# A change to a kernel

A Trainium2 kernel in Tile. Each change is traced through the code before it is run; then its result is given, and at the end why.

## The inputs

From the reference program:

~~~python
kernel_name = 'mk_adaln_d1_jaxref_r4_555c22'
~~~

The reference program's inputs, by name, type and shape:

~~~text
L0_attn_x: float32 [4, 512, 512]
L0_attn_Wq: float32 [512, 2048]
L0_attn_bq: float32 [2048]
L0_attn_Wk: float32 [512, 2048]
L0_attn_bk: float32 [2048]
L0_attn_Wv: float32 [512, 2048]
L0_attn_bv: float32 [2048]
L0_attn_Wo: float32 [2048, 512]
L0_attn_bo: float32 [512]
L0_ffn_gate_weight: float32 [8, 512]
L0_ffn_w_gate: float32 [8, 352, 512]
L0_ffn_w_up: float32 [8, 352, 512]
L0_ffn_w_down: float32 [8, 512, 352]
L0_ffn_sw_gate: float32 [704, 512]
L0_ffn_sw_up: float32 [704, 512]
L0_ffn_sw_down: float32 [512, 704]
L0_c: float32 [4, 512]
L0_wmod: float32 [512, 3072]
~~~

## The kernel

This version passes the check below. Parts that the changes do not touch are left out, as marked.

~~~python
from contextlib import ExitStack
import concourse.bass as bass
import concourse.tile as tile
from concourse import mybir
from concourse._compat import with_exitstack
from concourse.masks import make_causal_mask, make_identity
F32 = mybir.dt.float32
AF = mybir.ActivationFunctionType
ALU = mybir.AluOpType
AX = mybir.AxisListType
PSUM = bass.MemoryType.PSUM
P = 128
B, S, D = 4, 512, 512
H, DH = 16, 128
NE, F, NSH = 8, 352, 2
NC = D // P
NTB = S // P
GH = 4
NG = H // GH
# ... lines 20 to 27 left out
TOPK = 2
# ... lines 29 to 35 left out
SA, CA, GA, SB, CB, GB = range(6)
# ... lines 37 to 55 left out
):
# ... lines 57 to 59 left out
    const = ctx.enter_context(tc.tile_pool(name="const", bufs=1))
    psum = ctx.enter_context(tc.tile_pool(name="psum", bufs=2, space=PSUM))
    small = ctx.enter_context(tc.tile_pool(name="small", bufs=4))
    work = ctx.enter_context(tc.tile_pool(name="work", bufs=2))
    banks = ExitStack()
    attention = True
    psum2 = banks.enter_context(tc.tile_pool(name="psum2", bufs=1, space=PSUM))
    def bank(tag, name):
        if tag in ("ps", "pt"):
            return psum.tile([P, 512], F32, tag=tag, name=name)
        bufs = {"w": 3, "po": 1}.get(tag) if attention else 2
        return psum2.tile([P, 512], F32, tag=tag, bufs=bufs, name=name)
# ... lines 72 to 77 left out
    before = const.tile([P, P], F32, name="before")
    nc.gpsimd.affine_select(
# ... lines 80 to 82 left out
        fill=0.0,
# ... lines 84 to 87 left out
    rank = const.tile([P, NE], F32, name="rank")
    slot0 = const.tile([P, NE], F32, name="slot0")
    full = const.tile([P, B * NTB], F32, name="full")
    ltri = const.tile([P, NE, NE], F32, name="ltri")
    tileno = const.tile([P, NT], F32, name="tileno")
    nc.gpsimd.memset(ltri, 0.0)
    for e in range(NE):
        nc.gpsimd.memset(rank[:, e : e + 1], float(NE - e))
# ... lines 96 to 103 left out
    dram = ctx.enter_context(tc.tile_pool(name="dram", bufs=1, space=bass.MemoryType.DRAM))
    xs = dram.tile([NROW, D], F32, name="xs")
    ys = dram.tile([NT * P, D], F32, name="ys")
    cT = const.tile([P, NC, B], F32, name="cT")
    nc.sync.dma_start(out=cT, in_=cond)
    bqT = const.tile([P, H], F32, name="bqT")
    bkT = const.tile([P, H], F32, name="bkT")
    bvT = const.tile([P, H], F32, name="bvT")
    gwT = const.tile([P, NC, NE], F32, name="gwT")
    mod = const.tile([P, 2, NC, B], F32, name="mod")
    hots = [const.tile([P, B * NTB, NE], F32, name=f"hots_{k}") for k in range(TOPK)]
    cw = [const.tile([P, B * NTB], F32, name=f"cw_{k}") for k in range(TOPK)]
    slots = [const.tile([P, B * NTB], I32, name=f"slots_{k}") for k in range(TOPK)]
# ... lines 117 to 133 stand in the diff
        )
        return wm
    def modulate(sec, wm):
        pm = bank("ps", f"pm_{sec}")[:B, :]
        for c in range(NC):
            nc.tensor.matmul(
                pm, lhsT=cs[:, c, :], rhs=wm[:, c, :], start=(c == 0), stop=(c == NC - 1)
            )
        row = work.tile([B, D], F32, tag="gy", name=f"row_{sec}")
        if sec in (CA, CB):
            nc.vector.tensor_scalar_add(row, pm, 1.0)
        elif sec in (SA, SB):
            nc.vector.tensor_copy(row, pm)
        else:
            sgn = work.tile([B, D], F32, tag="gy", name=f"sgn_{sec}")
            nc.vector.tensor_scalar(sgn, pm, 0.0, 2.0, op0=ALU.is_ge, op1=ALU.mult)
# ... lines 150 to 154 left out
        if sec in (SA, CA):
            pt = bank("pt", f"pmt_{sec}")
            for c in range(NC):
                nc.tensor.transpose(
                    pt[:, c * B : (c + 1) * B], row[:, c * P : (c + 1) * P], ident[:B, :B]
                )
            nc.vector.tensor_copy(
                mod[:, sec].rearrange("p c b -> p (c b)"), pt[:, : NC * B]
            )
        else:
            nc.sync.dma_start(out=mod_rows[sec], in_=row)
    def spread(dst, sec, b=None):
        if b is None:
            src = mod_rows[sec].unsqueeze(0).to_broadcast([P, B, D])
        else:
            src = mod_rows[sec, b : b + 1, :].to_broadcast([P, D])
        nc.sync.dma_start(out=dst, in_=src)
    right = ExitStack()
# ... lines 173 to 192 stand in the diff
                op1=ALU.mult,
            )
        return xh
    def turned_block(b, n, xh, c):
        pt = bank("pt", f"pln_{n}_{b}_{c}")
        for t in range(NTB):
            nc.tensor.transpose(
# ... lines 200 to 217 stand in the diff
            for k in range(2)
        ]
        spread(rows[0], CB, b)
        spread(rows[1], SB, b)
        for t in range(NTB):
            nc.vector.tensor_mul(xh[:, t, :], xh[:, t, :], rows[0])
            nc.gpsimd.tensor_add(xh[:, t, :], xh[:, t, :], rows[1])
    def bc(a):
        return a.unsqueeze(2).to_broadcast([P, NTB, NE])
    def route(b, xh):
        def t8(tag):
# ... lines 229 to 254 stand in the diff
        nc.vector.tensor_reduce(red, sc, AX.X, ALU.add)
        nc.vector.reciprocal(red, red)
        nc.vector.tensor_tensor(sc, sc, bc(red), ALU.mult)
        blks = slice(b * NTB, (b + 1) * NTB)
        def top(k):
            best, first = t1(f"m{k}"), t1(f"f{k}")
            hot = hots[k][:, blks, :]
            nc.vector.tensor_reduce(best, sc, AX.X, ALU.max)
            nc.vector.tensor_tensor(hot, sc, bc(best), ALU.is_equal)
            nc.vector.tensor_tensor(
                hot, hot, rank.unsqueeze(1).to_broadcast([P, NTB, NE]), ALU.mult
            )
            nc.vector.tensor_reduce(first, hot, AX.X, ALU.max)
            nc.vector.tensor_tensor(hot, hot, bc(first), ALU.is_equal)
            return best, hot
        m1, hot1 = top(0)
        nc.vector.scalar_tensor_tensor(
            sc, hot1, -2.0, sc, op0=ALU.mult, op1=ALU.add
        )
        m2, hot2 = top(1)
        den = t1("den")
        nc.vector.tensor_add(den, m1, m2)
        nc.vector.tensor_scalar_add(den, den, 1e-20)
        nc.vector.reciprocal(den, den)
        nc.vector.tensor_mul(cw[0][:, blks], m1, den)
        nc.vector.tensor_mul(cw[1][:, blks], m2, den)
        yield
        hit = t8("hit")
# ... lines 283 to 286 left out
        pr = bank("pt", f"prk_{b}")[:, : NTB * NE]
# ... lines 288 to 297 left out
        nc.vector.tensor_tensor(
            at[:, blks, :],
            pr.rearrange("p (t e) -> p t e", e=NE),
            slot0.unsqueeze(1).to_broadcast([P, NTB, NE]),
            ALU.add,
        )
        for k, hot in ((0, hot1), (1, hot2)):
            mine, slot = t8("mine"), t1("slot")
            nc.vector.tensor_mul(mine, hot, at[:, blks, :])
            nc.vector.tensor_reduce(slot, mine, AX.X, ALU.add)
# ... lines 308 to 320 left out
    def plan_tiles(shp):
# ... lines 322 to 329 left out
        count = t("count", NE)
# ... lines 331 to 335 left out
        tiles = t("tiles", NE)
        nc.vector.tensor_reduce(tiles, begun, AX.X, ALU.add)
        upto = t("upto", NE, NE)
        nc.vector.tensor_tensor(upto, ltri, over(tiles, NE), ALU.mult)
        ends = t("ends", NE)
        nc.vector.tensor_reduce(ends, upto, AX.X, ALU.add)
        past = t("past", NT, NE)
        nc.vector.tensor_tensor(past, each(tileno, NE), over(ends, NT), ALU.is_ge)
        which = t("which", NT)
        nc.vector.tensor_reduce(which, past, AX.X, ALU.add)
        nc.vector.tensor_scalar_min(which, which, float(NE - 1))
        expert_of = t("expert_of", NT, dt=I32)
        nc.vector.tensor_copy(expert_of, which)
        step = t("step", NE)
        nc.vector.tensor_scalar(
            step, tiles, float(-P), float(CAP), op0=ALU.mult, op1=ALU.add
        )
        nc.vector.tensor_tensor(past, past, over(step, NT), ALU.mult)
        nc.vector.tensor_reduce(which, past, AX.X, ALU.add)
        nc.vector.scalar_tensor_tensor(
            which, tileno, float(P), which, op0=ALU.mult, op1=ALU.add
# ... lines 357 to 359 left out
        move = t("move", NE)
        nc.vector.tensor_sub(move, ends, tiles)
        nc.vector.scalar_tensor_tensor(
            move, move, float(P), slot0, op0=ALU.mult, op1=ALU.subtract
# ... lines 364 to 366 left out
        for k in range(TOPK):
            mine, row, found = t("mine", B * NTB, NE), t("row", B * NTB), t(f"rows{k}", B * NTB, dt=I32)
            nc.vector.tensor_mul(mine, hots[k], at)
            nc.vector.tensor_reduce(row, mine, AX.X, ALU.add)
            nc.vector.tensor_copy(found, row)
            rows.append(found)
# ... lines 373 to 379 left out
    def sums_of_b(eng, w):
        eng.tensor_sub(w[:, 4], w[:, 3], w[:, 1])
        eng.tensor_sub(w[:, 1], w[:, 1], w[:, 0])
        eng.tensor_sub(w[:, 5], w[:, 3], w[:, 1])
        eng.tensor_sub(w[:, 6], w[:, 5], w[:, 2])
    att = left.enter_context(tc.tile_pool(name="att", bufs=2))
    wts = right.enter_context(tc.tile_pool(name="wts", bufs=2, side="right"))
    def seven(name, n, mm, take):
        def product(k):
            w = bank("w", f"w{k}_{name}")[:, :n]
            mm(k - 1, w)
            return w
        def tmp(k):
            return att.tile(
                [P, S], F32, tag=k, bufs=2 if k == "u4" else 1, name=f"{k}_{name}"
# ... lines 395 to 407 stand in the diff
    def load_wq(j):
        w = wts.tile([P, 7, 2, DH], F32, tag="wq", name="wq")
        nc.sync.dma_start(out=w[:, :4].rearrange("p q c n -> p (q c n)"), in_=wq[j])
        sums_of_a(nc.gpsimd, w)
        return w
    def load_wk(i):
        w = wts.tile([P, 7, 2, DH], F32, tag="wk", name="wk")
        nc.sync.dma_start(out=w[:, :4].rearrange("p q c n -> p (q c n)"), in_=wk[i])
        sums_of_a(nc.gpsimd, w)
        return w
    def load_wv(g):
        w = wts.tile([P, 7, 2, 2 * DH], F32, tag="wv", bufs=1, name="wv")
# ... lines 420 to 422 left out
    def load_wo(b, g):
        w = att.tile([P, 2, 7, HW], F32, tag="wo", bufs=1, name=f"wo_{b}_{g}")
        nc.sync.dma_start(
            out=w[:, :, :4, :].rearrange("p h q n -> p h (q n)"),
            in_=wo[g].rearrange("p (h q) -> p h q", h=2),
        )
        nc.gpsimd.tensor_mul(
            w[:, :, :4, :].rearrange("p h (k s) n -> p h k (s n)", k=2),
            w[:, :, :4, :].rearrange("p h (k s) n -> p h k (s n)", k=2),
            ga_bc[b].unsqueeze(1).unsqueeze(1).to_broadcast([P, 2, 2, D]),
        )
        sums_of_b(nc.gpsimd, w.rearrange("p h q n -> p q h n"))
        return w
    def project_q(b, j, w, qT):
        def mm(i, dst):
            sa, sb_ = PROD[i]
            for c in range(2):
                nc.tensor.matmul(
                    dst,
                    lhsT=w[:, sa, c, :],
                    rhs=h7[b][:, sb_, c, :],
                    start=c == 0,
                    stop=c == 1,
                )
# ... lines 447 to 458 stand in the diff
            {
                "p1": lambda o, p: nc.scalar.activation(o, p, AF.Identity, bias=bias),
                "u2": lambda o, p, u: nc.vector.tensor_add(o, p, u),
# ... lines 462 to 476 stand in the diff
                for c in range(2):
                    nc.tensor.matmul(
                        dst[:, q * HW : (q + 1) * HW],
                        lhsT=ws2[q][:, sa, c, :],
                        rhs=h7[b][:, sb_, c, :],
                        start=q == 0 and c == 0,
                        stop=q == 1 and c == 1,
                    )
        def out(r, s):
            return kT[:, :, r, s * HW : (s + 1) * HW]
        def by_pair(a):
            return a.rearrange("p (q n) -> p q n", q=2)
        def biased(o, p, biases, scale=1.0):
            for q in range(2):
                nc.scalar.activation(
                    o[:, q], p[:, q], AF.Identity, bias=biases[q], scale=scale
                )
        def add(o, p, u, scale=qscale):
            nc.vector.scalar_tensor_tensor(
                o, by_pair(p), scale, by_pair(u), op0=ALU.mult, op1=ALU.add
            )
# ... lines 498 to 512 stand in the diff
            {
                "p1": lambda o, p: biased(by_pair(o), by_pair(p), bias, qscale),
                "u2": lambda o, p, u: add(by_pair(o), p, u),
                "u3": u3,
                "p5": lambda o, p: nc.scalar.mul(o, p, qscale),
                "22": lambda p5, u3: nc.gpsimd.tensor_add(
# ... lines 519 to 529 stand in the diff
        def mm(k, dst):
            sa, sb_ = PROD[k]
            for t2 in range(2):
                for c in range(2):
                    nc.tensor.matmul(
                        dst[:, t2 * HW : (t2 + 1) * HW],
                        lhsT=h7[b][:, sb_, c, t2 * P : (t2 + 1) * P],
                        rhs=w[:, sa, c, :],
# ... lines 538 to 550 stand in the diff
            {
                "p1": lambda o, p: nc.scalar.copy(o, p),
                "u2": lambda o, p, u: nc.vector.tensor_add(o, p, u),
                "u3": lambda o, p, u: nc.vector.tensor_add(o, p, u),
                "p5": lambda o, p: nc.scalar.copy(o, p),
                "22": lambda p5, u3: nc.gpsimd.tensor_add(
# ... lines 557 to 564 stand in the diff
        def mm(k, dst):
            sa, sb_ = PROD[k]
            for t2 in range(2):
                for hp in range(2):
                    nc.tensor.matmul(
                        dst[:, t2 * HW : (t2 + 1) * HW],
                        lhsT=oSs[hp][:, sa, t2 * P : (t2 + 1) * P],
                        rhs=w[:, hp, sb_, :],
                        start=t2 == 0 and hp == 0,
                        stop=t2 == 1 and hp == 1,
                    )
        def into(r, s):
            return xres[b][:, 2 * r : 2 * r + 2, s * HW : (s + 1) * HW]
# ... lines 578 to 584 stand in the diff
            nc.vector.tensor_sub(into(1, 0), into(1, 0), halves(p))
            add(nc.gpsimd, 1, 0, u3)
# ... lines 587 to 593 stand in the diff
            {
                "p1": lambda o, p: nc.scalar.copy(o, p),
                "u2": lambda o, p, u: nc.vector.tensor_add(o, p, u),
                "u3": lambda o, p, u: nc.vector.tensor_add(o, p, u),
                "p5": lambda o, p: nc.scalar.copy(o, p),
                "22": lambda p5, u3: add(nc.gpsimd, 1, 1, p5, u3),
                "21": less,
                "11": first,
                "12": last,
            },
# ... lines 604 to 611 stand in the diff
            ps = bank("ps", f"ps_{name}_{i}")
            q0 = h * S + i * P
            nc.tensor.matmul(
                ps[:, :n],
                lhsT=qT[:, q0 : q0 + P],
                rhs=kT[:, u // 2, u % 2, :n],
                start=True,
                stop=True,
            )
# ... lines 621 to 638 stand in the diff
            pt = bank("pt", f"ppt_{name}_{js[0]}")
            at = 0
            for j in js:
                for i in range(j, NTB):
                    nc.tensor.transpose(
                        pt[:, at : at + P],
                        prob[:, QO[i] + j * P : QO[i] + (j + 1) * P],
                        ident,
# ... lines 647 to 661 stand in the diff
            )
        nc.scalar.activation(
            oS[:, u % 2 : 4 : 2, :],
            po.rearrange("p (s n) -> p s n", s=2),
            AF.Identity,
            bias=bvT[:, h : h + 1],
# ... lines 668 to 676 stand in the diff
    wq_t = [load_wq(0), load_wq(1)]
    wv_t = [load_wv(0)]
# ... lines 679 to 690 stand in the diff
        gbo = work.tile([P, D], F32, tag="gy", name=f"gbo_{b}")
        nc.gpsimd.tensor_mul(gbo, bo_bc, ga_bc[b])
# ... lines 693 to 776 stand in the diff
                        with_bias(0)
                        wos[0] = load_wo(0, 0)
                    if mods:
# ... lines 780 to 793 stand in the diff
                        out=xs[k * n * P : (k + 1) * n * P, :].rearrange(
                            "(p n) (c w) -> p (n c) w", p=P, w=P
                        ),
                        in_=nothing.unsqueeze(1).to_broadcast([P, n * NC, P]),
                    )
            if G == NGB - 1:
                right.close()
# ... lines 801 to 808 stand in the diff
    attention = False
    psum2 = banks.enter_context(tc.tile_pool(name="psum3", bufs=2, space=PSUM))
    gb_bc = moe.tile([P, B, D], F32, tag="gb_bc", bufs=1, name="gb_bc")
    sgu = ws.rearrange("p (w c f) -> p w c f", w=2, c=NC)
    sdn = moe.tile([P, len(SCH), D], F32, tag="sdn", bufs=1, name="sdn")
    def shared_hidden(b, k):
        f0, fn = SCH[k]
        pg = bank("pj", f"pga_{b}_{k}")
        pu = bank("ps", f"pup_{b}_{k}")
        for w, ps in enumerate((pg, pu)):
            for c in range(NC):
                nc.tensor.matmul(
                    ps[:fn, :],
                    lhsT=sgu[:, w, c, f0 : f0 + fn],
                    rhs=h2s[b][:, c, :],
                    start=(c == 0),
                    stop=(c == NC - 1),
                )
        sg = moe.tile([P, S], F32, tag="sg", name=f"sg_{b}_{k}")
        nc.scalar.activation(sg[:fn, :], pg[:fn, :], AF.Silu)
        hid = moe.tile([P, S], F32, tag="hid", bufs=len(SCH) + 1, name=f"hid_{b}_{k}")
        nc.vector.tensor_mul(hid[:fn, :], sg[:fn, :], pu[:fn, :])
        return hid
    def shared_down(b, hids):
        for t in range(NTB):
            pd = bank("po", f"pd_{b}_{t}")
            for k, (_, fn) in enumerate(SCH):
# ... lines 836 to 843 left out
            sy = work.tile([P, D], F32, tag="gy", name=f"sy_{bt}")
            nc.vector.tensor_mul(sy, pd, gb_bc[:, b, :])
            nc.gpsimd.tensor_add(xres[b][:, t, :], xres[b][:, t, :], sy)
            if b >= half:
                finish(bt)
    wgu = [moe.tile([P, EGU], F32, tag=f"wgu{j}", bufs=1, name=f"wgu{j}") for j in range(2)]
    wdn = [moe.tile([P, EW - EGU], F32, tag=f"wdn{j}", bufs=1, name=f"wdn{j}") for j in range(2)]
# ... lines 851 to 857 left out
    def load_in(i):
        expert[i] = e = nc.sync.value_load(
            expert_of[0:1, i : i + 1], min_val=0, max_val=NE - 1
# ... lines 861 to 878 left out
    def tile_in(i, xt):
        pt = bank("pt", f"pxt_{i}")
# ... lines 881 to 890 left out
        for k, ps in enumerate((pg, pu)):
# ... lines 892 to 905 left out
    def tile_turn(i, ht):
        pt = bank("pt", f"pht_{i}")
# ... lines 908 to 913 left out
        nc.scalar.copy(hT_t[:96, 2, :], pt[:96, 2 * P : 3 * P])
        return hT_t
    def tile_down(i, hT_t):
        py = bank("po", f"pyt_{i}")
        for k, (_, fn) in enumerate(FCH):
            nc.tensor.matmul(
                py,
                lhsT=hT_t[:fn, k, :],
                rhs=wdn[i % 2][:fn, k * D : (k + 1) * D],
# ... lines 923 to 925 left out
        yt = moe.tile([P, D], F32, tag="yt", name=f"yt_{i}")
        nc.scalar.copy(yt, py)
# ... lines 928 to 930 left out
    half = B // 2
    def finish(bt):
        b, t = divmod(bt, NTB)
        nc.sync.dma_start(out=out[b, t * P : (t + 1) * P, :], in_=xres[b][:, t, :])
    y_sb = []
    def fetch(n, bt):
        if not y_sb:
            y_sb.append(work.tile([P, 2, TOPK, D], F32, tag="xh", bufs=1, name="y_sb"))
# ... lines 939 to 946 left out
    def combine(n, bt):
        b, t = divmod(bt, NTB)
        y1, y2 = (y_sb[0][:, n % 2, k, :] for k in range(TOPK))
        nc.vector.tensor_scalar_mul(y1, y1, cw[0][:, bt : bt + 1])
        nc.vector.scalar_tensor_tensor(
            y2, y2, cw[1][:, bt : bt + 1], y1, op0=ALU.mult, op1=ALU.add
        )
        nc.vector.tensor_mul(y2, y2, gb_bc[:, b, :])
        nc.gpsimd.tensor_add(xres[b][:, t, :], xres[b][:, t, :], y2)
        if b < half:
            finish(bt)
    with tc.manual_schedule(engines={ENG.PE, ENG.DVE, ENG.Activation, ENG.SP}):
        def load_h2(b):
            h2s[b] = moe.tile([P, NC, S], F32, tag="h2", bufs=2, name=f"h2s_{b}")
            nc.sync.dma_start(out=h2s[b].rearrange("p c s -> p (c s)"), in_=h2[b])
        load_h2(0)
        nc.sync.dma_start(
            out=sdn.rearrange("p k d -> p (k d)"), in_=wshr[:, 2 * NC * FS :]
# ... lines 965 to 971 stand in the diff
        first, rest = steps[: len(steps) // 2], steps[len(steps) // 2 :]
        hids = {b: [] for b in range(B)}
        def shared(b, k):
            hids[b].append(shared_hidden(b, k))
            if k == 0 and b % half > 0:
                shared_down(b - 1, hids.pop(b - 1))
        for n, step in enumerate(first):
            shared(*step)
            if n == 0:
                xh = normed(B - 1, 2)
                by_rows(B - 1, xh)
            elif n == 2:
# ... lines 984 to 995 stand in the diff
                load_down(1)
            elif n == 10:
                xts = {0: load_rows(0), 1: load_rows(1)}
        shared_down(half - 1, hids.pop(half - 1))
        turned = {0: tile_in(0, xts.pop(0))}
        flat, made = {}, {}
        for i in range(NT + 1):
            if i < NT:
                ht = tile_hidden(i, turned.pop(i))
# ... lines 1005 to 1007 left out
                if i + 1 < NT:
                    turned[i + 1] = tile_in(i + 1, xts.pop(i + 1))
            if i >= 1:
                yt = tile_down(i - 1, flat.pop(i - 1))
# ... lines 1012 to 1017 left out
        for n, step in enumerate(rest):
# ... lines 1019 to 1021 left out
            elif n <= len(order) // 2:
# ... lines 1023 to 1026 left out
            shared(*step)
        shared_down(B - 1, hids.pop(B - 1))
# ... lines 1029 to 1031 left out
def kernel(**inputs):
    import numpy as np
    import concourse.bacc as bacc
    from concourse.bass_utils import run_bass_kernel_spmd
    a = {k.removeprefix("L0_"): np.asarray(v) for k, v in inputs.items()}
    def per_head(v):
        return v.reshape(H, DH).T
# ... lines 1039 to 1044 left out
    def chunked(w):
        return w.T.reshape(NC, P, w.shape[0]).transpose(1, 0, 2)
# ... lines 1047 to 1091 left out
    for name, v in given.items():
        v = np.ascontiguousarray(v)
        arrays[f"in_{name}_dram"] = v
        args.append(
            nc.dram_tensor(
# ... lines 1097 to 1099 left out
    args.append(nc.dram_tensor("out_0_dram", (B, S, D), F32, kind="ExternalOutput").ap())
# ... lines 1101 to 1104 left out
~~~

## The check

Each version is built for the chip and then run in the instruction-level simulator with its race detector on. The run must end, and the outputs must be finite and agree with the reference within bounds. A version can fail by a data race, a semaphore race, a deadlock, NaN or inf, wrong values, a read of memory that it has not written, or a refusal by the build. The simulator fills memory that was never written with NaN and refuses most reads of bytes that still belong to an earlier tile. Tile gives a tile its slot at its first write; tiles of one tag take their slots in the order in which the code first writes them, while other ready work may be reordered; a deadlock over slots is found when the kernel is built.

## Change 1, to the kernel above

~~~diff
--- before.py
+++ after.py
@@ -117,17 +117,14 @@
     at = const.tile([P, B * NTB, NE], F32, name="at")
     seen = const.tile([P, B * NTB + 1, NE], F32, name="seen")
     nc.gpsimd.memset(seen[:, 0, :], 0.0)
-    xr = dram.tile([B // 2, P, NTB * D], F32, name="xr")
+    xr = dram.tile([B - 1, P, NTB * D], F32, name="xr")
     h2 = dram.tile([B, P, NC * S], F32, name="h2")
     xres = {}
-    def load_x(b):
-        xres[b] = work.tile([P, NTB, D], F32, tag="xres", name=f"xres_{b}")
-        nc.sync.dma_start(out=xres[b], in_=x[b].rearrange("(t p) d -> p t d", p=P))
     mod_rows = dram.tile([6, B, D], F32, name="mod_rows")
     cs = small.tile([P, NC, B], F32, tag="cs", bufs=1, name="cs")
     nc.scalar.activation(cs, cT, AF.Silu)
     def load_wmod(pool, tag, sec):
-        wm = pool.tile([P, NC, D], F32, tag=tag, bufs=3 if tag == "qT" else 1, name=f"wm_{sec}")
+        wm = pool.tile([P, NC, D], F32, tag=tag, bufs=2 if tag == "kT" else 1, name=f"wm_{sec}")
         nc.sync.dma_start(
             out=wm,
             in_=wmod[:, sec * D : (sec + 1) * D].rearrange("(c p) n -> p c n", p=P),
@@ -173,20 +170,24 @@
     left = ExitStack()
     h2s = {}
     def normed(b, n):
+        if n == 1:
+            src = xh = late["first"]
+        else:
+            src = xres[b]
+            xh = work.tile([P, NTB, D], F32, tag="xh", bufs=1, name=f"xh_{n}_{b}")
         mv = small.tile([P, NTB, 2], F32, tag="mv", name=f"mv_{n}_{b}")
         for t in range(NTB):
             st = small.tile([P, 6], F32, tag="st", name=f"st_{n}_{b}_{t}")
-            nc.vector.bn_stats(st, xres[b][:, t, :])
+            nc.vector.bn_stats(st, src[:, t, :])
             nc.vector.bn_aggr(mv[:, t, :], st)
         rstd = small.tile([P, NTB], F32, tag="rstd", name=f"rstd_{n}_{b}")
         nc.vector.tensor_scalar_add(rstd, mv[:, :, 1], EPS)
         nc.vector.reciprocal(rstd, rstd)
         nc.scalar.activation(rstd, rstd, AF.Sqrt)
-        xh = work.tile([P, NTB, D], F32, tag="xh", bufs=1, name=f"xh_{n}_{b}")
         for t in range(NTB):
             nc.vector.tensor_scalar(
                 xh[:, t, :],
-                xres[b][:, t, :],
+                src[:, t, :],
                 mv[:, t, 0:1],
                 rstd[:, t : t + 1],
                 op0=ALU.subtract,
@@ -200,18 +201,17 @@
                 pt[:, t * P : (t + 1) * P], xh[:, t, c * P : (c + 1) * P], ident
             )
         return pt
-    def turn(b, xh, dst):
-        for c in range(NC):
-            pt = turned_block(b, 1, xh, c)
-            kh, c2 = divmod(c, 2)
-            nc.vector.tensor_scalar(
-                dst[:, 2 * kh : 2 * kh + 2, c2, :],
-                pt.rearrange("p (s w) -> p s w", s=2),
-                mod[:, CA, c, b : b + 1],
-                mod[:, SA, c, b : b + 1],
-                op0=ALU.mult,
-                op1=ALU.add,
-            )
+    def turn(b, c, xh, dst):
+        pt = turned_block(b, 1, xh, c)
+        kh, c2 = divmod(c, 2)
+        nc.vector.tensor_scalar(
+            dst[:, 2 * kh : 2 * kh + 2, c2, :],
+            pt.rearrange("p (s w) -> p s w", s=2),
+            mod[:, CA, c, b : b + 1],
+            mod[:, SA, c, b : b + 1],
+            op0=ALU.mult,
+            op1=ALU.add,
+        )
     def by_rows(b, xh):
         rows = [
             work.tile([P, D], F32, tag=f"rows{k}", bufs=1, name=f"rows{k}_{b}")
@@ -229,26 +229,36 @@
             return small.tile([P, NTB, NE], F32, tag=tag, bufs=2, name=f"{tag}_{b}")
         def t1(tag):
             return small.tile([P, NTB], F32, tag=tag, bufs=2, name=f"{tag}_{b}")
-        pl = bank("ps", f"prt_{b}")[:, : NTB * NE].rearrange("p (t e) -> p t e", e=NE)
+        sc, red = t8("sc"), t1("red")
+        hTs = {}
+        def logits(c):
+            pl = bank("w" if attention else "po", f"prt_{b}_{c}")[:, : NTB * NE]
+            for t in range(NTB):
+                nc.tensor.matmul(
+                    pl[:, t * NE : (t + 1) * NE],
+                    lhsT=hTs[c][:, t * P : (t + 1) * P],
+                    rhs=gwT[:, c, :],
+                    start=(t == 0),
+                    stop=(t == NTB - 1),
+                )
+            pl = pl.rearrange("p (t e) -> p t e", e=NE)
+            if c == 0:
+                nc.vector.tensor_copy(sc, pl)
+            else:
+                nc.vector.tensor_add(sc, sc, pl)
         for c in range(NC):
             pt = turned_block(b, 2, xh, c)
             if b + 1 < B:
-                hT = work.tile([P, S], F32, tag="gy", name=f"hT_{b}_{c}")
+                hTs[c] = work.tile([P, S], F32, tag="gy", name=f"hT_{b}_{c}")
             else:
-                hT = h2s[b][:, c, :]
-            nc.scalar.copy(hT, pt)
+                hTs[c] = h2s[b][:, c, :]
+            nc.scalar.copy(hTs[c], pt)
             if b + 1 < B:
-                nc.sync.dma_start(out=h2[b, :, c * S : (c + 1) * S], in_=hT)
-            for t in range(NTB):
-                nc.tensor.matmul(
-                    pl[:, t, :],
-                    lhsT=hT[:, t * P : (t + 1) * P],
-                    rhs=gwT[:, c, :],
-                    start=(c == 0 and t == 0),
-                    stop=(c == NC - 1 and t == NTB - 1),
-                )
-        sc, red = t8("sc"), t1("red")
-        nc.vector.tensor_copy(sc, pl)
+                nc.sync.dma_start(out=h2[b, :, c * S : (c + 1) * S], in_=hTs[c])
+            if c > 0:
+                logits(c - 1)
+            yield
+        logits(NC - 1)
         nc.vector.tensor_reduce(red, sc, AX.X, ALU.max)
         nc.vector.tensor_tensor(sc, sc, bc(red), ALU.subtract)
         nc.scalar.activation(sc, sc, AF.Exp)
@@ -395,13 +405,25 @@
             )[:, :n]
         p1, u2, u3, p5 = (tmp(k) for k in ("p1", "u2", "u3", "p5"))
         take["p1"](p1, product(1))
+        yield
         take["u2"](u2, product(6), p1)
+        yield
         take["u3"](u3, product(7), u2)
-        take["p5"](p5, product(5))
-        take["22"](p5, u3)
+        yield
+        w5 = product(5)
+        if "p5" in take:
+            take["p5"](p5, w5)
+        take["22"](p5 if "p5" in take else w5, u3)
+        u4 = None
+        if "u4" in take:
+            u4 = tmp("u4")
+            take["u4"](u4, p5 if "p5" in take else w5, u2)
+        yield
         take["21"](product(4), u3)
+        yield
         take["11"](product(2), p1)
-        take["12"](product(3), p5, u2, tmp)
+        yield
+        take["12"](product(3), *((p5, u2) if u4 is None else (u4,)))
     sbk = const.tile([P, H], F32, name="sbk")
     dbk = const.tile([P, H // 2], F32, name="dbk")
     dbq = const.tile([P, H // 2], F32, name="dbq")
@@ -447,12 +469,8 @@
         tokens = qT.rearrange("p (t j) -> p t j", j=H)
         def out(r, s):
             return tokens[:, s * HW : (s + 1) * HW, j + r * (H // 2)]
-        def last(p, p5, u2, tmp):
-            u4 = tmp("u4")
-            nc.gpsimd.tensor_add(u4, p5, u2)
-            nc.vector.tensor_add(out(0, 1), p, u4)
         bias, d = bqT[:, j : j + 1], dbq[:, j : j + 1]
-        seven(
+        yield from seven(
             f"q_{b}_{j}",
             HW,
             mm,
@@ -462,15 +480,14 @@
                 "u3": lambda o, p, u: nc.vector.scalar_tensor_tensor(
                     o, p, d, u, op0=ALU.add, op1=ALU.add
                 ),
-                "p5": lambda o, p: nc.scalar.copy(o, p),
-                "22": lambda p5, u3: nc.gpsimd.tensor_add(out(1, 1), p5, u3),
+                "22": lambda p, u3: nc.vector.tensor_add(out(1, 1), p, u3),
+                "u4": lambda o, p, u2: nc.vector.tensor_add(o, p, u2),
                 "21": lambda p, u3: nc.vector.tensor_sub(out(1, 0), u3, p),
                 "11": lambda p, p1: nc.vector.tensor_add(out(0, 0), p, p1),
-                "12": last,
+                "12": lambda p, u4: nc.vector.tensor_add(out(0, 1), p, u4),
             },
         )
-    def project_k(b, g, ws2):
-        kT = att.tile([P, 2, 2, S], F32, tag="kT", bufs=1, name=f"kT_{b}_{g}")
+    def project_k(b, g, ws2, kT):
         def mm(k, dst):
             sa, sb_ = PROD[k]
             for q in range(2):
@@ -498,15 +515,11 @@
         i = g * 2
         bias = [sbk[:, 2 * k : 2 * k + 1] for k in (i, i + 1)]
         d = [dbk[:, k : k + 1] for k in (i, i + 1)]
-        def last(p, p5, u2, tmp):
-            u4 = tmp("u4")
-            nc.gpsimd.tensor_add(u4, p5, u2)
-            add(out(0, 1), p, u4)
         def u3(o, p, u):
             ub = att.tile([P, S], F32, tag="u4", bufs=2, name=f"u4_{b}_{g}")
             biased(by_pair(ub), by_pair(u), d)
             add(by_pair(o), p, ub)
-        seven(
+        yield from seven(
             f"k_{b}_{g}",
             S,
             mm,
@@ -519,11 +532,11 @@
                     out(1, 1), by_pair(p5), by_pair(u3)
                 ),
                 "21": lambda p, u3: add(out(1, 0), p, u3, -qscale),
+                "u4": lambda o, p5, u2: nc.gpsimd.tensor_add(o, p5, u2),
                 "11": lambda p, p1: add(out(0, 0), p, p1),
-                "12": last,
+                "12": lambda p, u4: add(out(0, 1), p, u4),
             },
         )
-        return kT
     def halves(a):
         return a.rearrange("p (t n) -> p t n", t=2)
     def project_v(b, g, w, v):
@@ -538,13 +551,9 @@
                         start=t2 == 0 and c == 0,
                         stop=t2 == 1 and c == 1,
                     )
-        def last(p, p5, u2, tmp):
-            u4 = tmp("u4")
-            nc.gpsimd.tensor_add(u4, p5, u2)
-            nc.vector.tensor_add(out(0, 1), halves(p), halves(u4))
         def out(r, s):
             return v[:, 2 * s : 2 * s + 2, r * HW : (r + 1) * HW]
-        seven(
+        yield from seven(
             f"v_{b}_{g}",
             S,
             mm,
@@ -557,8 +566,9 @@
                     out(1, 1), halves(p5), halves(u3)
                 ),
                 "21": lambda p, u3: nc.vector.tensor_sub(out(1, 0), halves(u3), halves(p)),
+                "u4": lambda o, p5, u2: nc.gpsimd.tensor_add(o, p5, u2),
                 "11": lambda p, p1: nc.vector.tensor_add(out(0, 0), halves(p), halves(p1)),
-                "12": last,
+                "12": lambda p, u4: nc.vector.tensor_add(out(0, 1), halves(p), halves(u4)),
             },
         )
     def project_out(b, g, oSs, w):
@@ -578,7 +588,7 @@
         def add(eng, r, s, *terms):
             for t in terms:
                 eng.tensor_add(into(r, s), into(r, s), halves(t))
-        def last(p, p5, u2, tmp):
+        def last(p, p5, u2):
             add(nc.vector, 0, 1, p)
             add(nc.gpsimd, 0, 1, p5, u2)
         def less(p, u3):
@@ -587,7 +597,7 @@
         def first(p, p1):
             add(nc.vector, 0, 0, p)
             add(nc.gpsimd, 0, 0, p1)
-        seven(
+        yield from seven(
             f"o_{b}_{g}",
             S,
             mm,
@@ -604,8 +614,7 @@
         )
     QO = [i * (i + 1) // 2 * P for i in range(NTB)]
     KO = [0, 512, 896, 1152]
-    def scores(name, u, h, qT, kT):
-        prob = att.tile([P, 10 * P], F32, tag="prob", name=f"prob_{name}")
+    def scores(name, u, h, qT, kT, prob):
         rsum = small.tile([P, NTB], F32, tag="rsum", name=f"rsum_{name}")
         for i in range(NTB):
             n = (i + 1) * P
@@ -621,18 +630,17 @@
             nc.vector.tensor_add(ps[:, n - P : n], ps[:, n - P : n], cmask)
             nmax = small.tile([P, 1], F32, tag="nmax", name=f"nmax_{name}_{i}")
             nc.vector.tensor_reduce(nmax, ps[:, :n], AX.X, ALU.max, negate=True)
+            blk = prob[:, QO[i] : QO[i] + n]
             nc.scalar.activation(
-                prob[:, QO[i] : QO[i] + n],
-                ps[:, :n],
-                AF.Exp,
-                bias=nmax,
-                accum_out=rsum[:, i : i + 1],
-            )
-        nc.vector.reciprocal(rsum, rsum)
-        for i in range(NTB):
-            blk = prob[:, QO[i] : QO[i] + (i + 1) * P]
-            nc.vector.tensor_scalar_mul(blk, blk, rsum[:, i : i + 1])
-        return prob
+                blk, ps[:, :n], AF.Exp, bias=nmax, accum_out=rsum[:, i : i + 1]
+            )
+            if i + 1 == NTB:
+                nc.vector.reciprocal(rsum, rsum)
+                for k in range(NTB):
+                    blk = prob[:, QO[k] : QO[k] + (k + 1) * P]
+                    nc.scalar.mul(blk, blk, rsum[:, k : k + 1])
+            else:
+                yield
     def attend(name, u, h, prob, v, oS):
         probT = att.tile([P, 10 * P], F32, tag="probT", bufs=1, name=f"probT_{name}")
         for js in ((0,), (1,), (2, 3)):
@@ -647,15 +655,16 @@
                     )
                     at += P
             dst = probT[:, KO[js[0]] : KO[js[0]] + at]
-            if js[0] == 0:
+            if js[0] != 1:
                 nc.vector.tensor_copy(dst, pt[:, :at])
             else:
                 nc.scalar.copy(dst, pt[:, :at])
+            yield
         po = bank("po", f"po_{name}")
         for j in range(NTB):
             nc.tensor.matmul(
                 po[:, j * P :],
-                lhsT=v[:, j, u * DH : (u + 1) * DH],
+                lhsT=v()[:, j, u * DH : (u + 1) * DH],
                 rhs=probT[:, KO[j] : KO[j] + (NTB - j) * P],
                 start=(j == 0),
                 stop=(j == NTB - 1),
@@ -668,9 +677,18 @@
         )
         if u % 2 == 1:
             sums_of_a(nc.gpsimd, oS)
-    wm = load_wmod(work, "xh", SA)
-    load_x(0)
-    wm2 = load_wmod(att, "v", CA)
+    h7, ga_bc, late = {}, {}, {}
+    def load_first(b):
+        late["first"] = work.tile([P, NTB, D], F32, tag="xh", bufs=1, name=f"xh_1_{b}")
+        nc.sync.dma_start(
+            out=late["first"], in_=x[b].rearrange("(t p) d -> p t d", p=P)
+        )
+    def load_x(b):
+        xres[b] = work.tile([P, NTB, D], F32, tag="xres", bufs=1, name=f"xres_{b}")
+        nc.sync.dma_start(out=xres[b], in_=x[b].rearrange("(t p) d -> p t d", p=P))
+    wm = load_wmod(att, "v", SA)
+    load_first(0)
+    wm2 = load_wmod(att, "kT", CA)
     for dst, src in ((bqT, bq), (bkT, bk), (bvT, bv), (gwT, router)):
         nc.sync.dma_start(out=dst, in_=src)
     wk_t = [load_wk(0), load_wk(1)]
@@ -679,12 +697,15 @@
     nc.vector.tensor_scalar_mul(sbk, bkT, qscale)
     nc.vector.tensor_sub(dbk, sbk[:, 1:H:2], sbk[:, 0:H:2])
     nc.vector.tensor_sub(dbq, bqT[:, H // 2 :], bqT[:, : H // 2])
-    h7, ga_bc = {}, {}
     bo_bc = const.tile([P, D], F32, name="bo_bc")
-    def quadrants(b, xh):
+    def quadrants(b):
         h7[b] = att.tile([P, 7, 2, HW], F32, tag="h7", bufs=1, name=f"h7_{b}")
-        turn(b, xh, h7[b])
-        sums_of_b(nc.vector, h7[b])
+        for c in range(NC):
+            turn(b, c, late["first"], h7[b])
+            if c == NC - 1:
+                sums_of_b(nc.vector, h7[b])
+            else:
+                yield
     def with_bias(b):
         ga_bc[b] = att.tile([P, D], F32, tag="ga_bc", bufs=1, name=f"ga_bc_{b}")
         spread(ga_bc[b], GA, b)
@@ -693,84 +714,125 @@
         for t in range(NTB):
             nc.gpsimd.tensor_add(xres[b][:, t, :], xres[b][:, t, :], gbo)
     NGB = B * NG
-    vs, oSs, wos = {}, {}, {}
+    kTs, vs, oSs, wos, qTs = {}, {}, {}, {}, {}
     def next_k(G):
         b, g = divmod(G, NG)
-        kT = project_k(b, g, [wk_t.pop(0), wk_t.pop(0)])
+        kTs[G] = att.tile([P, 2, 2, S], F32, tag="kT", name=f"kT_{b}_{g}")
+        yield from project_k(b, g, [wk_t.pop(0), wk_t.pop(0)], kTs[G])
         if G + 1 < NGB:
             wk_t.extend(load_wk(2 * ((g + 1) % NG) + q) for q in range(2))
-        return kT
-    def next_q(b, j, qT):
-        project_q(b, j, wq_t.pop(0), qT)
+    def next_q(b, j):
+        if j == 0:
+            qTs[b] = att.tile([P, H * S], F32, tag="qT", bufs=1, name=f"qT_{b}")
+        yield from project_q(b, j, wq_t.pop(0), qTs[b])
         if j + 2 < H // 2 or b + 1 < B:
             wq_t.append(load_wq((j + 2) % (H // 2)))
+    def queries(b):
+        return in_order(*(next_q(b, j) for j in range(H // 2)))
     def next_v(G):
         b, g = divmod(G, NG)
         vs[G] = att.tile([P, NTB, GH * DH], F32, tag="v", bufs=1, name=f"v_{G}")
-        project_v(b, g, wv_t.pop(0), vs[G])
+        yield from project_v(b, g, wv_t.pop(0), vs[G])
         if G + 1 < NGB:
             wv_t.append(load_wv((g + 1) % NG))
     def next_o(G):
-        project_out(*divmod(G, NG), oSs.pop(G), wos.pop(G))
-        if G + 1 < NGB:
+        yield from project_out(*divmod(G, NG), oSs.pop(G), wos.pop(G))
+        if (G + 1) % NG:
             wos[G + 1] = load_wo(*divmod(G + 1, NG))
+    def first_half(G, u, prob):
+        b, g = divmod(G, NG)
+        yield from scores(f"{G}_{u}", u, g * GH + u, qTs[b], kTs[G], prob)
     def second_half(G, u, prob):
         if u % 2 == 0:
             oSs.setdefault(G, []).append(
                 att.tile([P, 7, HW], F32, tag="oS", name=f"oS_{G}_{u}")
             )
         h = G % NG * GH + u
-        attend(f"{G}_{u}", u, h, prob, vs[G], oSs[G][-1])
-    def queries(b):
-        return att.tile([P, H * S], F32, tag="qT", bufs=1, name=f"qT_{b}")
-    late = {}
-    def second_norm(b, step):
-        if step == 0:
-            late["xh"] = normed(b, 2)
-            by_rows(b, late["xh"])
-            if b < B // 2:
-                nc.sync.dma_start(out=xr[b], in_=xres[b].rearrange("p t d -> p (t d)"))
-        elif step == 1:
-            late["routing"] = route(b, late["xh"])
-            next(late["routing"])
-        else:
-            next(late["routing"])
+        yield from attend(f"{G}_{u}", u, h, prob, lambda: vs[G], oSs[G][-1])
+    def second_norm(b):
+        xh = normed(b, 2)
+        by_rows(b, xh)
+        if b < B - 1:
+            nc.sync.dma_start(out=xr[b], in_=xres[b].rearrange("p t d -> p (t d)"))
+        yield
+        yield from route(b, xh)
+    def by_turns(*gens):
+        gens = list(gens)
+        while gens:
+            for gen in list(gens):
+                if next(gen, gens) is gens:
+                    gens.remove(gen)
+                yield
+    def in_order(*gens):
+        for gen in gens:
+            while next(gen, gens) is not gens:
+                yield
+            yield
+    def weave(main, n, fill, count):
+        done = 0
+        for k in range(n):
+            next(main, None)
+            while done * n < count * (k + 1):
+                done += 1
+                next(fill, None)
+    def drain(gen):
+        for _ in gen:
+            pass
+    SEVEN = 7
     with tc.manual_schedule(engines={ENG.PE}):
         modulate(SA, wm)
         modulate(CA, wm2)
-        quadrants(0, normed(0, 1))
+        normed(0, 1)
+        drain(quadrants(0))
+        load_x(0)
         nc.sync.dma_start(out=bo_bc, in_=bo.to_broadcast([P, D]))
-        kT = next_k(0)
-        qT = queries(0)
-        for j in range(H // 2):
-            next_q(0, j, qT)
+        drain(next_k(0))
+        weave(queries(0), 8 * SEVEN, next_v(0), SEVEN)
         mods = [GA, SB, CB, GB]
         wm = load_wmod(work, "xh", mods[0])
         pending = None
+        fill = iter(())
         for G in range(NGB):
             b, g = divmod(G, NG)
             for u in range(GH):
-                prob = scores(f"{G}_{u}", u, g * GH + u, qT, kT)
-                if u == 1 and g > 0:
-                    next_o(G - 1)
-                elif u == 3 and G + 1 < NGB:
-                    if g + 1 == NG:
-                        qT_next = queries(b + 1)
-                    kT = next_k(G + 1)
+                prob = att.tile([P, 10 * P], F32, tag="prob", name=f"prob_{G}_{u}")
+                parts = [first_half(G, u, prob)]
                 if pending is not None:
-                    second_half(*pending)
+                    parts.append(second_half(*pending))
                 pending = (G, u, prob)
+                count = 0
                 if u == 0:
-                    next_v(G)
+                    fill = keys = next_k(G + 1) if g < 3 else iter(())
+                    count = 2
+                elif u == 1 and g > 0:
+                    fill = in_order(next_v(G), next_o(G - 1))
+                    count = 2 * SEVEN
+                elif u == 2 and g == 3 and b + 1 < B:
+                    fill = in_order(quadrants(b + 1), next_k(G + 1))
+                    count = NC
+                elif u == 2 and 0 < g < 3:
+                    fill = keys
+                    count = 2
+                else:
+                    count = 3 if g < 3 else SEVEN
+                if g == 0 and b > 0 and u < 3:
+                    if u == 0:
+                        late["second"] = second_norm(b - 1)
+                        next(late["second"])
+                    elif u == 1:
+                        fill = by_turns(fill, late["second"])
+                        count = 5
+                    else:
+                        count = 9
+                main = by_turns(*parts)
+                weave(main, 4 * len(parts), fill, count)
+                if u == 3 or (u == 1 and g > 0):
+                    drain(fill)
+                    fill = iter(())
                 if g == 3 and u == 3 and b + 1 < B:
-                    qT = qT_next
-                    for j in range(H // 2):
-                        if j == 2:
-                            second_half(*pending)
-                            pending = None
-                        elif j == 4:
-                            next_o(G)
-                        next_q(b + 1, j, qT)
+                    long = in_order(second_half(*pending), next_o(G), next_v(G + 1))
+                    weave(queries(b + 1), 8 * SEVEN, long, 4 + 2 * SEVEN)
+                    pending = None
                 if mods:
                     modulate(mods[0], wm)
                     if mods.pop(0) == GA:
@@ -780,14 +842,13 @@
                         wm = load_wmod(work, "xh", mods[0])
                 if b + 1 < B:
                     if (g, u) == (1, 2):
-                        load_x(b + 1)
-                    elif (g, u) == (2, 0):
-                        late["first"] = normed(b + 1, 1)
-                    elif (g, u) == (3, 1):
-                        quadrants(b + 1, late["first"])
-                        with_bias(b + 1)
-                if b > 0 and g == 0 and u < 3:
-                    second_norm(b - 1, u)
+                        load_first(b + 1)
+                    elif (g, u) == (2, 1):
+                        normed(b + 1, 1)
+                if b > 0 and (g, u) == (0, 3):
+                    load_x(b)
+                    with_bias(b)
+                    wos[G] = load_wo(b, 0)
                 if 1 <= G <= NFILL // GH + 1 and GH * (G - 1) + u < NFILL:
                     k, n = GH * (G - 1) + u, NROW // P // NFILL
                     nc.sync.dma_start(
@@ -801,8 +862,8 @@
         shp = right.enter_context(tc.tile_pool(name="shared", bufs=1, side="right"))
         ws = shp.tile([P, 2 * NC * FS], F32, name="ws")
         nc.sync.dma_start(out=ws, in_=wshr[:, : 2 * NC * FS])
-        second_half(*pending)
-        next_o(NGB - 1)
+        drain(second_half(*pending))
+        drain(next_o(NGB - 1))
     left.close()
     banks.close()
     moe = left.enter_context(tc.tile_pool(name="moe", bufs=2, reuse_waits="tile"))
@@ -965,7 +1026,7 @@
         )
         spread(gb_bc, GB)
         load_h2(1)
-        for b in range(half):
+        for b in range(B - 1):
             xres[b] = moe.tile([P, NTB, D], F32, tag=f"xr{b}", bufs=1, name=f"xr_{b}")
             nc.sync.dma_start(out=xres[b].rearrange("p t d -> p (t d)"), in_=xr[b])
         steps = [(b, k) for b in range(B) for k in range(len(SCH))]
@@ -984,12 +1045,13 @@
                 h2s[B - 1] = moe.tile([P, NC, S], F32, tag="h2b", bufs=1, name="h2s_last")
                 routing = route(B - 1, xh)
                 next(routing)
-            elif n == 5:
+            elif 2 < n < 7:
+                next(routing)
+            elif n == 7:
                 next(routing)
                 expert_of, row_of, rows = plan_tiles(shp)
-            elif n == 6:
                 load_h2(2)
-            elif n == 7:
+            elif n == 8:
                 load_in(0)
                 load_in(1)
                 load_down(0)
~~~

### Trace

1. The diff in order, without judgement.
 - `xr` grows to `B - 1` DRAM rows. `load_x` moves down, and tag `xres` goes from 2 bufs to 1. `load_wmod` takes 2 bufs for tag `kT`.
 - `normed` with n == 1 works in place in `late["first"]` (tag `xh`).
 - `turn` takes one block c.
 - `route` becomes a longer generator. Its logits go per chunk into bank `w` (attention) or `po`, and are summed in SBUF `sc`.
 - `seven` becomes a generator: six yields, an optional `p5`, and a `u4` entry. The q, k, v and out projections use `yield from`.
 - `project_q` drops `p5` and reads `w5` directly. `kT` is now passed in, from a tile with the pool's 2 bufs.
 - `scores` and `attend` yield. The scaling moves to ScalarE, and `v` becomes a lambda.
 - New helpers are `by_turns`, `in_order`, `weave` and `drain`. The main loop is woven.
 - After attention, `xres` is reloaded for `B - 1` batches, and the routing steps are spread over n = 2 to 7.

2. Space. Is any pool pushed over? `kT` is 2*2*512*4 = 8192 bytes, so a second buffer adds 8 KiB to `att`. `xres` is 4*512*4 = 8192 bytes, so losing a buffer takes 8 KiB from `work`. After attention, tag `xr2` adds 8 KiB to `moe` while `work` stays 8 KiB smaller. Growth balances, and the total cannot be formed from the printed lines.

3. PSUM banks in attention: `ps` 2, `pt` 2, `w` 3, `po` 1, which is 8 banks. Afterwards `pj` and `po` have 2 each with `ps` and `pt`, again 8. `route` switches tag with `attention`, and `psum3` allots `po` when it is False. No overflow here.

4. Operand legality. In `project_q`, `"22": lambda p, u3: nc.vector.tensor_add(out(1, 1), p, u3)` has one PSUM input and one SBUF input on VectorE. `"u4": ... nc.vector.tensor_add(o, p, u2)` has the same form. The Trainium skill's PSUM page bars GpSimd from PSUM and allows VectorE one PSUM tensor input, so both are legal. In k and v, `u4` runs on GpSimd with `p5` and `u2`, both SBUF. `nc.scalar.mul(blk, blk, rsum...)` is SBUF to SBUF. All legal.

5. Startup. `wm` sits in `v`, `wm2` in `kT`, and `late["first"]` in `xh`. `modulate(SA)` and `modulate(CA)` read the weights. `normed(0, 1)` then reads `src[:, t, :]` for statistics before overwriting the same element positions with an elementwise op. `drain(quadrants(0))` writes all four blocks and then the sums of `h7`. `drain(next_k(0))` runs one `seven` alone: p1, u2, u3 and p5 are each written once and read to the end. That stretch closes.

6. First weave: `weave(queries(0), 8 * SEVEN, next_v(0), SEVEN)`. One `seven` has 6 yields, so 7 calls of `next` finish it; `in_order` turns the finishing call into a yield. Query j therefore takes k = 7j to 7j+6, 56 in all. The fill condition is `done * 56 < 7 * (k + 1)`. At k = 0 it is 0 < 7, so one v step runs. At k = 7 it is 56 < 56, false. At k = 8 it is 56 < 63, true. The v steps land at k = 0, 8, 16, 24, 32, 40 and 48. Two `seven` bodies are thus open together.

7. Do they share temporaries? `tmp` is printed as `att.tile([P, S], F32, tag=k, bufs=2 if k == "u4" else 1, ...)`, and the diff leaves it. Tag `p1` has one slot for q and v alike; so has `u2`, and so has `u3`. The order of first writes to `p1` is q0 (k = 0), v (k = 0), q1 (k = 7).

8. Does q0 get through? PE runs under `manual_schedule(engines={ENG.PE})`, in code order. At k = 0, q0's product 1 takes one `w` bank and ScalarE drains it into p1(q0). v's product 1 takes another bank; its copy into p1(v) needs the slot that q0 holds until `take["11"](product(2), p1)` at k = 5. That v bank stays held. The two other `w` banks serve q0's products 6, 7, 5, 4 and 2 in turn, since each consumer has its inputs: u2 from p1(q0), u3 from u2, u4 from `w5` and u2. After k = 5, p1(q0) is released and v's copy runs. The interleaving at k = 0 is survived, then.

9. Does q1 get through? p1(v) now owns the only `p1` slot. Its readers are v's u2 at v step 1 (k = 8) and v's `11` at v step 5, placed at k = 40. It cannot be released before PE executes v's product 2 at k = 40.
 - k = 7: q1's product 1 fills one `w` bank. Its consumer, the activation into p1(q1), waits for the slot of p1(v). The bank stays held.
 - k = 8: q1's product 6 fills a second `w` bank. `take["u2"](u2, product(6), p1)` reads p1(q1), which is unwritten. The bank stays held.
 - k = 8, fill: v's product 6 fills the third bank. Its u2(v) comes after u2(q1) in tag `u2`, with one slot and first writes in code order, so it waits as well.
 - k = 9: q1's product 7 needs a `w` bank, and all three are held.

10. Could another order free it? If u2(v) were let in ahead, v's bank would come free and q1's product 7 would take it at k = 9; its consumer needs u2(q1), which needs p1(q1). At k = 10, q1's product 5 then finds three banks held by q1's products 1, 6 and 7. Tag `w` is itself first written in code order, so v's product 2 cannot overtake. The cycle is: v's product 2 waits for a bank after q1's products, q1's banks wait for p1(q1), p1(q1) waits for the release of p1(v), and that waits for v's product 2. Reordering on VectorE, ScalarE or GpSimd does not break it, because no ready consumer exists.

11. Remaining places, briefly. Later weaves such as `weave(queries(b + 1), 8 * SEVEN, long, ...)` open `seven` bodies together in the same way. Fills inside the G loop run through `in_order`, so there one `seven` follows another. `route` advances: one `next` at n == 2, four at n = 3 to 6, one at n == 7; its yields are four in the chunk loop and one after `cw`, with the later lines left out. `xr[b]` is written for b < 3 and read for b in range(3), which match. None of these comes before step 9.

12. Weighing. Space balances in the printed changes, the operands are legal, and the DRAM ranges match. The circular wait over `p1` (one slot) and `w` (three banks) arises in the first weave and holds under any order of the free engines. Since slots are assigned when the kernel is built, the forecast is a deadlock found there.

Verdict before the run: it deadlocks (chance of passing: 5 in 100).

### Result

The version deadlocked.

~~~text
DeadlockException: Deadlock detected!
Tile wv_727 (needed by I-728, InstDMACopy from kernel.py::442) is waiting for a slot of tag 'wv' (without tag= or offset=, a tile's tag is its name) of pool 'wts' (bufs=1); all of that tag's slots are held by wv_239.
Tile wm_3_853 (needed by I-854, InstDMACopy from kernel.py::128) is waiting for a slot of tag 'xh' of pool 'work' (bufs=1); all of that tag's slots are held by wm_2_773.
Tile p1_q_0_1_448 (needed by I-455, InstActivation from kernel.py::478) is waiting for a slot of tag 'p1' of pool 'att' (bufs=1); all of that tag's slots are held by p1_v_0_0_406.
Tile w7_q_0_1_466 (needed by I-467, InstMatmult from kernel.py::462) is waiting for a slot of tag 'w' of pool 'psum2' (bufs=3); all of that tag's slots are held by w1_q_0_1_452, w6_q_0_1_456, w6_v_0_0_460.
Tile wq_488 (needed by I-489, InstDMACopy from kernel.py::432) is waiting for a slot of tag 'wq' (without tag= or offset=, a tile's tag is its name) of pool 'wts' (bufs=2); all of that tag's slots are held by wq_233, wq_442.
Tile wk_977 (needed by I-978, InstDMACopy from kernel.py::437) is waiting for a slot of tag 'wk' (without tag= or offset=, a tile's tag is its name) of pool 'wts' (bufs=2); all of that tag's slots are held by wk_384, wk_390.
Tile wo_0_1_1345 (needed by I-1346, InstDMACopy from kernel.py::447) is waiting for a slot of tag 'wo' of pool 'att' (bufs=1); all of that tag's slots are held by wo_0_0_846.
Tile xres_1_3272 (needed by I-3273, InstDMACopy from kernel.py::688) is waiting for a slot of tag 'xres' of pool 'work' (bufs=1); all of that tag's slots are held by xres_0_327.
If the tiles on a line above must be live at the same time, raise bufs= for their tag or give some of them another tag.
  line 1163, in kernel: with tile.TileContext(nc) as tc:
~~~

## Trying a fix

Step 9 found it: p1_q_0_1 waits on p1_v_0_0, while three `w` banks are held. Contrary to step 11, `keys`, paused after two steps for g 1 and 2, would block v likewise. The query stream needs its own temporaries; `keys` must start after v and out.

~~~diff
--- before.py
+++ after.py
@@ -402,7 +402,8 @@
         def tmp(k):
             return att.tile(
-                [P, S], F32, tag=k, bufs=2 if k == "u4" else 1, name=f"{k}_{name}"
+                [P, n], F32, tag=k if n == S else f"{k}_half", bufs=1, name=f"{k}_{name}"
             )[:, :n]
-        p1, u2, u3, p5 = (tmp(k) for k in ("p1", "u2", "u3", "p5"))
+        p1, u2, u3 = (tmp(k) for k in ("p1", "u2", "u3"))
+        p5 = tmp("p5") if "p5" in take else None
         take["p1"](p1, product(1))
         yield
@@ -517,5 +518,5 @@
         d = [dbk[:, k : k + 1] for k in (i, i + 1)]
         def u3(o, p, u):
-            ub = att.tile([P, S], F32, tag="u4", bufs=2, name=f"u4_{b}_{g}")
+            ub = att.tile([P, S], F32, tag="u4", bufs=1, name=f"u4_{b}_{g}")
             biased(by_pair(ub), by_pair(u), d)
             add(by_pair(o), p, ub)
@@ -804,5 +805,5 @@
                 if u == 0:
                     fill = keys = next_k(G + 1) if g < 3 else iter(())
-                    count = 2
+                    count = 2 if g == 0 else 0
                 elif u == 1 and g > 0:
                     fill = in_order(next_v(G), next_o(G - 1))
@@ -813,5 +814,5 @@
                 elif u == 2 and 0 < g < 3:
                     fill = keys
-                    count = 2
+                    count = 4
                 else:
                     count = 3 if g < 3 else SEVEN
~~~

Query temporaries no longer compete with v or out, and no two full-width bodies stay open together, so each `w` bank has a ready consumer. Four half-width tags add 4 KiB; the second `u4` slot returns 2 KiB, and its two uses in k follow one another. The net 2 KiB may overflow SBUF, whose total is not fully printed, and a later wait may have been hidden. Success is somewhat likelier than failure. Chance of passing: 64 in 100.

The patched version passed the check.

The pass confirms that the reported cycle is gone and that the added slots fit; the patched version was not run on a chip. The patch cures the fault and keeps q woven with v and out. It gives up the k steps at `u == 0` for g 1 and 2 and the second full-width `u4` slot. "`keys` must start after" is too strong: second `p1` and `u2` slots, if they fit, would also serve. No hunk was tested alone.

## Why change 1 failed

A one-slot tag shared by two open `seven` bodies is safe only if its holder's last read does not lie, in the fixed PE order, behind products that need the waiting body's PSUM banks. `tmp` gives every body the same tags, and PE follows code order. In the kernel before the change, each `seven` ran to its end before the next began, so that last read always came first.

On a chip. The build stops while the instructions are being ordered, so no program exists and nothing reaches a chip.

The trace in hindsight. The forecast was right, for the reported cause. Steps 6 to 9 decided it: the weave's v steps, the single `p1` slot and the three held banks.

One claim in step 11 is false: "there one `seven` follows another". For g = 1 and 2 the k body is left open after two steps at `u == 0`, while `in_order(next_v(G), next_o(G - 1))` is run and drained at `u == 1`. These bodies all have n = `S`, so tags for half width would not part them, and the patched version moves the start of k to `u == 2` instead. The failing run stopped at the earlier cycle, so this second one never showed by itself.

Step 10's alternative order is not run; the message shows step 9's order. Step 2 left the space total open. The pass shows that the patched version fits; by the count above it asks for 2 KiB more per partition than change 1, so change 1 should fit as well. Step 11's claim that `weave(queries(b + 1), 8 * SEVEN, long, ...)` opens bodies together holds, and the half-width tags separate q from v and out there too.

To carry over. When run-to-the-end helpers become generators and two are woven, check for each one-slot tag they share whether the holder's last read lies, in the fixed PE order, behind products of the other that need the same few PSUM slots.
